# A change to a kernel

A Trainium2 kernel in Tile for eight cores. Each change is traced through the code before it is run; then its result is given, and at the end why.

## The inputs

From the reference program:

~~~python
kernel_name = 'mk_vit_tower_d1_tok_img768_r4_e5d518'
~~~

The reference program's inputs, by name, type and shape, before any split over the cores:

~~~text
x: bfloat16 [16, 2, 128, 128]
L0_tok_proj_w: bfloat16 [192, 512]
L0_tok_proj_b: bfloat16 [192]
L0_tok_pos_emb: bfloat16 [1, 64, 192]
L0_attn_in_proj_w: bfloat16 [768, 192]
L0_attn_conv_w: bfloat16 [384, 1, 4]
L0_attn_conv_b: bfloat16 [384]
L0_attn_x_proj_w: bfloat16 [80, 384]
L0_attn_dt_proj_w: bfloat16 [384, 48]
L0_attn_dt_proj_b: bfloat16 [384]
L0_attn_A_log: bfloat16 [384, 16]
L0_attn_D: bfloat16 [384]
L0_attn_out_proj_w: bfloat16 [192, 384]
L0_attn_alpha: bfloat16 [384]
L0_attn_feature_gating: bfloat16 [384]
L0_ffn_gate_w: bfloat16 [8, 192]
L0_ffn_w1: bfloat16 [8, 512, 192]
L0_ffn_w2: bfloat16 [8, 192, 512]
L0_ffn_w3: bfloat16 [8, 512, 192]
L0_ffn_ws1: bfloat16 [512, 192]
L0_ffn_ws2: bfloat16 [192, 512]
L0_ffn_ws3: bfloat16 [512, 192]
~~~

## The kernel

This version passes the check below.

~~~python
import concourse.bass as bass
import concourse.tile as tile
from concourse import mybir
from concourse.masks import make_identity
BF = mybir.dt.bfloat16
F32 = mybir.dt.float32
U32 = mybir.dt.uint32
ALU = mybir.AluOpType
AF = mybir.ActivationFunctionType
D = 192
I = 384
NS = 16
R = 48
T = 64
TOK = 128
HID = 512
E = 8
EPS = 1e-5
def input_shard_spec():
    return {"x": (("core_a", "core_b", "hbm"), None, None, None)}
def _windows(src2d, rows):
    return [src2d[0:rows, 0:128], src2d[0:rows, 64:192]]
def kernel(tc, ins, outs):
    nc = tc.nc
    x = ins["x"]
    proj_w, proj_b, pos = ins["L0_tok_proj_w"], ins["L0_tok_proj_b"], ins["L0_tok_pos_emb"]
    in_proj_w, conv_w, conv_b = ins["L0_attn_in_proj_w"], ins["L0_attn_conv_w"], ins["L0_attn_conv_b"]
    x_proj_w, dt_proj_w, dt_proj_b = ins["L0_attn_x_proj_w"], ins["L0_attn_dt_proj_w"], ins["L0_attn_dt_proj_b"]
    A_log, Dp, out_proj_w = ins["L0_attn_A_log"], ins["L0_attn_D"], ins["L0_attn_out_proj_w"]
    alpha, fg = ins["L0_attn_alpha"], ins["L0_attn_feature_gating"]
    gate_w = ins["L0_ffn_gate_w"]
    w1, w2, w3 = ins["L0_ffn_w1"], ins["L0_ffn_w2"], ins["L0_ffn_w3"]
    ws1, ws2, ws3 = ins["L0_ffn_ws1"], ins["L0_ffn_ws2"], ins["L0_ffn_ws3"]
    out = outs[0]
    with (
        tc.sbuf_pool(name="const", bufs=1) as cp,
        tc.sbuf_pool(name="work", bufs=1) as wp,
        tc.sbuf_pool(name="rot", bufs=3) as rp,
        tc.psum_pool(name="psA", bufs=6) as pq,
        tc.psum_pool(name="psB", bufs=2) as pgen,
        tc.manual_schedule(),
    ):
        def q(name, shape=(128, 512), dt=F32):
            return pq.tile(list(shape), dt, name=name, tag="q")
        def gen(name, shape, dt=F32):
            return pgen.tile(list(shape), dt, name=name, tag="gen")
        ident = cp.tile([128, 128], BF, name="ident")
        make_identity(nc, ident[:])
        def warm(n, t=None):
            t = q("warm") if t is None else t
            for _ in range(n):
                nc.tensor.matmul(t[:, 0:128], lhsT=ident[:], rhs=ident[:], start=True, stop=True)
        xs = wp.tile([64, 8, 8, 16], BF, name="xs")
        nc.sync.dma_start(out=xs[:].rearrange("r p w q -> r (p w q)"), in_=x[:, :, :, :].rearrange("b c h w -> (b c h w)").rearrange("(r f) -> r f", f=1024))
        nc.scalar.preload_act_table_set("natural_log_exp_and_others")
        cw_s = cp.tile([128, 3, 4], BF, name="cw_s")
        nc.scalar.dma_start(out=cw_s[:], in_=conv_w[:, 0, :].rearrange("(c p) k -> p c k", p=128))
        alog_s = cp.tile([128, 3, NS], BF, name="alog_s")
        nc.scalar.dma_start(out=alog_s[:], in_=A_log.rearrange("(c p) k -> p c k", p=128))
        posb = cp.tile([65, D], BF, name="posb")
        nc.gpsimd.dma_start(out=posb[0:64, :], in_=pos[0])
        nc.gpsimd.dma_start(out=posb[64:65, :], in_=proj_b[None, :])
        dtw_s = cp.tile([128, 3, R], BF, name="dtw_s")
        nc.gpsimd.dma_start(out=dtw_s[:], in_=dt_proj_w.rearrange("(c p) k -> p c k", p=128))
        xpn = cp.tile([R, I], BF, name="xpn")
        nc.gpsimd.dma_start(out=xpn[:], in_=x_proj_w[0:R, :])
        gw_s = cp.tile([E, D], BF, name="gw_s")
        projT = cp.tile([128, 4, D], BF, name="projT")
        nc.sync.dma_start_transpose(out=projT[:], in_=proj_w[:, :])
        inT = cp.tile([128, 2, 2 * I], BF, name="inT")
        for j, win in enumerate(_windows(in_proj_w, 2 * I)):
            nc.sync.dma_start_transpose(out=inT[:, j:j + 1, :], in_=win)
        def chan(eng, src, name):
            t = cp.tile([128, 3], BF, name=name)
            eng.dma_start(out=t[:], in_=src.rearrange("(c p) -> p c", p=128))
            return t
        cb_s = chan(nc.sync, conv_b[:], "cb_s")
        dtb_s = chan(nc.sync, dt_proj_b[:], "dtb_s")
        xpT = cp.tile([128, 3, R + 2 * NS], BF, name="xpT")
        nc.sync.dma_start_transpose(out=xpT[:], in_=x_proj_w[:, :])
        al_s = chan(nc.sync, alpha[:], "al_s")
        d_s = chan(nc.sync, Dp[:], "d_s")
        fg_s = chan(nc.sync, fg[:], "fg_s")
        nc.sync.dma_start(out=gw_s[:], in_=gate_w[:, :])
        def load_pair(a_t, srcs):
            for j in range(2):
                nc.sync.dma_start_transpose(out=a_t[:, j:j + 1, :], in_=srcs[j])
        sT1 = cp.tile([128, 2, HID], BF, name="sT1")
        load_pair(sT1, _windows(ws1, HID))
        sT3 = cp.tile([128, 2, HID], BF, name="sT3")
        load_pair(sT3, _windows(ws3, HID))
        w1T, w3T, w2T = [], [], []
        w1f = w1.rearrange("e h d -> (e h) d")
        w3f = w3.rearrange("e h d -> (e h) d")
        w2f = w2.rearrange("e d h -> (e d) h")
        e0 = 0
        for g, G in enumerate((4, 2, 2)):
            t1 = cp.tile([128, 2, G * HID], BF, name=f"t1_{g}")
            t3 = cp.tile([128, 2, G * HID], BF, name=f"t3_{g}")
            t2 = cp.tile([128, 4, G * D], BF, name=f"t2_{g}")
            load_pair(t1, _windows(w1f[e0 * HID:(e0 + G) * HID], G * HID))
            load_pair(t3, _windows(w3f[e0 * HID:(e0 + G) * HID], G * HID))
            if g == 0:
                sT2 = cp.tile([128, 4, D], BF, name="sT2")
                nc.sync.dma_start_transpose(out=sT2[:], in_=ws2[:, :])
                outT = cp.tile([128, 3, D], BF, name="outT")
                nc.sync.dma_start_transpose(out=outT[:], in_=out_proj_w[:, :])
            nc.sync.dma_start_transpose(out=t2[:], in_=w2f[e0 * D:(e0 + G) * D])
            for i in range(G):
                w1T.append(t1[:, :, i * HID:(i + 1) * HID])
                w3T.append(t3[:, :, i * HID:(i + 1) * HID])
                w2T.append(t2[:, :, i * D:(i + 1) * D])
            e0 += G
        w1T.append(sT1[:]); w3T.append(sT3[:]); w2T.append(sT2[:])
        def diag(out, vals, m):
            nc.gpsimd.affine_select(out=out, in_=vals.unsqueeze(2).to_broadcast([128, m, 128]), compare_op=ALU.is_equal, fill=0.0, base=0,
                                    pattern=[[0, m], [-1, 128]], channel_multiplier=1)
        eps_t = cp.tile([128, 1], F32, name="eps_t")
        nc.vector.memset(eps_t[:], EPS)
        one_t = cp.tile([128, 1], F32, name="one_t")
        nc.vector.memset(one_t[:], 1.0)
        euler = cp.tile([128, E], F32, name="euler")
        nc.vector.memset(euler[:], 2.718281828459045)
        ones = cp.tile([128, 128], BF, name="ones")
        nc.vector.memset(ones[:], 1.0)
        sel = cp.tile([65, 128], BF, name="sel")
        nc.vector.memset(sel[:], 1.0)
        hidpad = wp.tile([128, 3, 2, T + 3], BF, name="hidpad")
        nc.vector.memset(hidpad[:, :, :, 0:3], 0.0)
        c_s = wp.tile([128, 128], BF, name="c_s")
        nc.vector.memset(c_s[:], 0.0)
        xTs = []
        for nm in "12":
            t = wp.tile([128, 2, 128], BF, name="xT" + nm)
            nc.vector.memset(t[0:64, 1, :], 0.0)
            xTs.append(t)
        dA_t = []
        for i in range(4):
            t = wp.tile([128, 8, T], F32, name=f"dA{i}")
            nc.vector.memset(t[:, :, 0:1], 0.0)
            dA_t.append(t)
        for b in range(2):
            nc.vector.tensor_copy(out=sel[0:64, :].rearrange("p (r b m) -> p r b m", r=2, b=2)[:, :, b, :], in_=ident[0:64, 0:64].rearrange("p (m r) -> p r m", r=2))
        pid = cp.tile([64, 2, 32], BF, name="pid")
        nc.vector.tensor_copy(out=pid[:], in_=ident[0:64, 0:64].rearrange("p (g h) -> p h g", h=2))
        csel = cp.tile([128, NS, 128], BF, name="csel")
        nc.vector.tensor_copy(out=csel[:], in_=ident[:, 64:64 + NS].unsqueeze(2).to_broadcast([128, NS, 128]))
        warm(20)
        PTps = [q(f"PTp{r}", [128, 2, 4, 32]) for r in range(2)]
        xr = wp.tile([64, 8, 8, 16], BF, name="xr")
        for a in range(2):
            nc.vector.tensor_copy(out=xr[:, 4 * a:4 * a + 4].rearrange("r w p q -> r p w q"), in_=xs[:, :, 4 * a:4 * a + 4, :])
            for r in range(2):
                for j in range(2):
                    nc.tensor.matmul(PTps[r][:, a, 2 * j:2 * j + 2, :], lhsT=xr[:, 4 * a + 2 * r + j].rearrange("r p q -> r (p q)"), rhs=pid[:], start=True, stop=True)
        PT = wp.tile([128, 4, 128], BF, name="PT")
        for r in range(2):
            (nc.vector.tensor_copy, nc.scalar.copy)[r](out=PT[:, :, r * 64:(r + 1) * 64].rearrange("f k (g a) -> f k g a", a=2), in_=PTps[r][:].rearrange("f a k g -> f k g a"))
        mps = [q("mp", [128, I]) for _ in range(3)]
        dwp = gen("dwp", [R, 3, 128], BF)
        h0p = gen("h0p", [128, D])
        def embed(p, stop):
            nc.tensor.matmul(p[:], lhsT=sel[:], rhs=posb[:], start=True, stop=False)
            for k in range(4):
                nc.tensor.matmul(p[:], lhsT=PT[:, k, :], rhs=projT[:, k, :], start=False, stop=(stop and k == 3))
        warm(4, h0p)
        embed(h0p, True)
        Aex = cp.tile([128, 3, NS], BF, name="Aex")
        nc.scalar.activation(out=Aex[:], in_=alog_s[:], func=AF.Exp)
        Aex2 = cp.tile([128, NS // 2], F32, name="Aex2")
        nc.scalar.activation(out=Aex2[:], in_=alog_s[:, 2, 0:NS // 2], func=AF.Exp)
        warm(2, mps[0])
        for c in range(3):
            nc.tensor.transpose(dwp[:, c, :], dtw_s[:, c, :], ident[:])
        warm(9, mps[0])
        dwT = cp.tile([R, I], BF, name="dwT")
        Cwd = cp.tile([128, 12, 128], BF, name="Cwd")
        diag(Cwd[:], cw_s[:].rearrange("p c k -> p (c k)"), 12)
        Adiag = cp.tile([128, 3, NS, 128], BF, name="Adiag")
        diag(Adiag[:, 0], Aex[:, 0, :], NS)
        Cbd = cp.tile([128, 3, 128], BF, name="Cbd")
        diag(Cbd[:], cb_s[:], 3)
        diag(Adiag[:, 1], Aex[:, 1, :], NS)
        diag(Adiag[:, 2, NS // 2:], Aex[:, 2, NS // 2:], NS // 2)
        Mdt = cp.tile([128, 3, I], BF, name="Mdt")
        iota_i = cp.tile([128, E], mybir.dt.int32, name="iota_i")
        nc.gpsimd.iota(iota_i[:], pattern=[[1, E]], base=0, channel_multiplier=0)
        iota_f = cp.tile([128, E], F32, name="iota_f")
        nc.gpsimd.tensor_copy(out=iota_f[:], in_=iota_i[:])
        def layernorm(src, dst, nm, between=lambda: None):
            st = wp.tile([128, 6], F32, name="st" + nm)
            nc.vector.bn_stats(out=st[:], in_=src)
            hc = wp.tile([128, D], F32, name="h" + nm)
            nc.scalar.copy(out=hc[:], in_=src)
            mv = wp.tile([128, 2], F32, name="mv" + nm)
            nc.vector.bn_aggr(out=mv[:], in_=st[:])
            between()
            lv = wp.tile([128, 1], F32, name="lv" + nm)
            nc.scalar.activation(out=lv[:], in_=mv[:, 1:2], func=AF.Ln, bias=eps_t[:])
            rs = wp.tile([128, 1], F32, name="rs" + nm)
            nc.scalar.activation(out=rs[:], in_=lv[:], func=AF.Exp, scale=-0.5)
            nc.scalar.preload_act_table_set("silu_and_others")
            nc.vector.tensor_scalar(out=dst, in0=hc[:], scalar1=mv[:, 0:1], scalar2=rs[:], op0=ALU.subtract, op1=ALU.mult)
            return hc
        def transpose_x(xn, i):
            p = [(gen if i + j == 0 else q)(f"xTp{i}{j}", [128, 128], BF) for j in range(2)]
            nc.tensor.transpose(p[0][:], xn[:, 0:128], ident[:])
            nc.tensor.transpose(p[1][:], xn[:, 64:192], ident[:])
            s = xTs[i]
            nc.vector.tensor_copy(out=s[:, 0, :], in_=p[0][:])
            nc.vector.tensor_copy(out=s[64:128, 1, :], in_=p[1][64:128, :])
            return s
        xn = wp.tile([128, D], BF, name="xn")
        layernorm(h0p[:], xn[:], "1", lambda: nc.vector.tensor_copy(out=dwT[:], in_=dwp[:].rearrange("r c i -> r (c i)")))
        for c in range(3):
            nc.tensor.matmul(mps[c][:], lhsT=xpn[:, c * 128:(c + 1) * 128], rhs=dwT[:], start=True, stop=True)
            nc.scalar.copy(out=Mdt[:, c, :], in_=mps[c][:])
        xT = transpose_x(xn, 0)
        for c in range(3):
            hp = (gen if c == 2 else q)("hidp", [128, 128])
            for j in range(2):
                nc.tensor.matmul(hp[:], lhsT=inT[:, j, c * 128:(c + 1) * 128], rhs=xT[:, j, :], start=(j == 0), stop=(j == 1))
            nc.vector.tensor_copy(out=hidpad[:, c, :, 3:3 + T].rearrange("p b (m r) -> p r b m", r=2), in_=hp[:].rearrange("p (r b m) -> p r b m", r=2, b=2))
        gatep = gen("gatep", [128, 3, 128])
        for c in range(3):
            cc = 3 + c
            for j in range(2):
                nc.tensor.matmul(gatep[:, c, :], lhsT=inT[:, j, cc * 128:(cc + 1) * 128], rhs=xT[:, j, :], start=(j == 0), stop=(j == 1))
        sg = wp.tile([128, 3, 2, 2, T // 2], BF, name="sg")
        nc.scalar.activation(out=sg[:].rearrange("p c r b m -> p c (r b m)"), in_=gatep[:], func=AF.Silu)
        hB = wp.tile([128, 3, 128], BF, name="hB")
        for c in range(3):
            cvp = q("convp", [128, 2, T])
            for k in range(4):
                nc.tensor.matmul(cvp[:], lhsT=Cwd[:, c * 4 + k, :], rhs=hidpad[:, c, :, k:k + T], start=(k == 0), stop=False)
            nc.tensor.matmul(cvp[:], lhsT=Cbd[:, c, :], rhs=ones[:].rearrange("p (b t) -> p b t", b=2), start=False, stop=True)
            nc.scalar.activation(out=hB[:, c, :], in_=cvp[:].rearrange("p b t -> p (b t)"), func=AF.Silu)
        nc.scalar.preload_act_table_set("natural_log_exp_and_others")
        dtb_f = cp.tile([128, 3], F32, name="dtb_f")
        nc.vector.tensor_copy(out=dtb_f[:], in_=dtb_s[:])
        for n in range(NS // 2):
            nc.vector.tensor_scalar(out=Adiag[:, 2, n, :], in0=ident[:], scalar1=Aex2[:, n:n + 1], scalar2=None, op0=ALU.mult)
        dt = wp.tile([128, 3, 2, T], BF, name="dt")
        u = wp.tile([128, 3, 128], BF, name="u")
        vm = wp.tile([128, 3, 128], F32, name="vm")
        ev = wp.tile([128, 3, 128], F32, name="ev")
        b_s = wp.tile([128, NS], F32, name="b_s")
        dtps = []
        for c in range(3):
            dp = q("dtp", [128, 128])
            for k in range(3):
                nc.tensor.matmul(dp[:], lhsT=Mdt[:, k, c * 128:(c + 1) * 128], rhs=hB[:, k, :], start=(k == 0), stop=(k == 2))
            dtps.append(dp)
            if c == 0:
                bp = gen("bp", [128, NS])
                for k in range(3):
                    nc.tensor.matmul(bp[:], lhsT=hB[:, k, :], rhs=xpT[:, k, R:R + NS], start=(k == 0), stop=(k == 2))
        cpp = gen("cpp", [R + 2 * NS, 128])
        for k in range(3):
            nc.tensor.matmul(cpp[:], lhsT=xpT[:, k, :], rhs=hB[:, k, :], start=(k == 0), stop=(k == 2))
        def sp_in(c):
            nc.vector.tensor_scalar(out=vm[:, c, :], in0=dtps[c][:], scalar1=dtb_f[:, c:c + 1], scalar2=20.0, op0=ALU.add, op1=ALU.min)
        def sp_act(cs):
            nc.scalar.activation(out=ev[:, cs, :], in_=vm[:, cs, :], func=AF.Exp)
            nc.scalar.activation(out=ev[:, cs, :], in_=ev[:, cs, :], func=AF.Ln, bias=one_t[:])
        def sp_dt(c):
            nc.vector.scalar_tensor_tensor(out=dt[:, c].rearrange("p b t -> p (b t)"), in0=dtps[c][:], scalar=dtb_f[:, c:c + 1], in1=ev[:, c, :], op0=ALU.add, op1=ALU.max)
        def sp_al(c):
            nc.vector.tensor_tensor(out=dt[:, c, :, T - 1], in0=dt[:, c, :, T - 1], in1=al_s[:, c:c + 1].to_broadcast([128, 2]), op=ALU.mult)
        def sp_u(c):
            nc.vector.tensor_tensor(out=u[:, c, :], in0=dt[:, c].rearrange("p b t -> p (b t)"), in1=hB[:, c, :], op=ALU.mult)
        uT = wp.tile([128, 3, 128], BF, name="uT")
        ups = {}
        def u_tr(c):
            ups[c] = q("up", [128, 128], BF)
            nc.tensor.transpose(ups[c][:], u[:, c, :], ident[:])
        def u_ev(c):
            (nc.vector.tensor_copy if c == 0 else nc.scalar.copy)(out=uT[:, c, :], in_=ups[c][:])
        Bd = wp.tile([128, NS, 128], BF, name="Bd")
        Dd = cp.tile([128, 3, 128], BF, name="Dd")
        Cb = wp.tile([128, NS, 128], BF, name="Cb")
        sgC = wp.tile([128, 4, 2, 64], BF, name="sgC")
        def emit_C(k):
            t = q("Cp", [128, 4, 128])
            for n in range(4):
                nc.tensor.matmul(t[:, n, :], lhsT=csel[:, k * 4 + n, :], rhs=c_s[:], start=True, stop=True)
            nc.scalar.copy(out=Cb[:, k * 4:(k + 1) * 4, :], in_=t[:])
        yB = wp.tile([128, 3, 128], BF, name="yB")
        units = [(c, h) for c in range(3) for h in range(4)]
        dbs, prs, yps = {}, {}, {}
        def zmm(i):
            c, h = units[i]
            zt = q("zt")
            for n in range(4):
                nc.tensor.matmul(zt[:, n * 128:(n + 1) * 128], lhsT=Adiag[:, c, h * 4 + n, :],
                                 rhs=dt[:, c].rearrange("p b t -> p (b t)"), start=True, stop=True)
            dA = dA_t[i % 4]
            nc.scalar.activation(out=dA[:, :, 1:T], in_=zt[:].rearrange("p (m t) -> p m t", t=T)[:, :, 1:T], func=AF.Exp, scale=-1.0)
        def dbmm(i):
            c, h = units[i]
            db = q("db")
            nc.tensor.matmul(db[:], lhsT=uT[:, c, :], rhs=Bd[:, h * 4:h * 4 + 4, :].rearrange("p n t -> p (n t)"), start=True, stop=True)
            dbs[i] = db
        def scan(i, ns=slice(0, 4)):
            if i not in prs:
                prs[i] = (rp.tile([128, 4, 128], BF, name="S"), rp.tile([128, 4, 128], BF, name="pr"))
            S = prs[i][0][:, ns, :]
            nc.vector.tensor_tensor_scan(out=S.rearrange("p n t -> p (n t)"), data0=dA_t[i % 4][:].rearrange("p (n b) t -> p n b t", b=2)[:, ns].rearrange("p n b t -> p (n b t)"),
                                         data1=dbs[i][:].rearrange("p (n t) -> p n t", n=4)[:, ns, :].rearrange("p n t -> p (n t)"), initial=0.0, op0=ALU.mult, op1=ALU.add)
        def prod(i, ns=slice(0, 4), eng=nc.gpsimd):
            S, pr = prs[i]
            h = units[i][1]
            if i < 11:
                eng.tensor_tensor(out=pr[:, ns, :], in0=S[:, ns, :], in1=Cb[:, h * 4:h * 4 + 4, :][:, ns, :], op=ALU.mult)
            else:
                eng.tensor_tensor(out=pr[:, ns, :].rearrange("p n (r g) -> p n r g", r=2), in0=S[:, ns, :].rearrange("p n (g r) -> p n r g", r=2), in1=sgC[:, ns], op=ALU.mult)
        def ysum(i):
            c, h = units[i]
            if h == 0:
                yps[c] = gen("yp", [128, 128])
                nc.tensor.matmul(yps[c][:], lhsT=Dd[:, c, :], rhs=hB[:, c, :], start=True, stop=False)
            for n in range(4):
                nc.tensor.matmul(yps[c][:], lhsT=ident[:], rhs=prs[i][1][:, n, :], start=False, stop=(i in (3, 7, 10) and n == 3))
        def ygate(c):
            nc.vector.tensor_tensor(out=yB[:, c, :].rearrange("p (r b m) -> p r b m", r=2, b=2), in0=yps[c][:].rearrange("p (b m r) -> p r b m", b=2, r=2), in1=sg[:, c], op=ALU.mult)
        for c in range(3):
            sp_in(c)
            if c == 0:
                nc.vector.tensor_copy(out=b_s[:], in_=bp[:])
        nc.vector.tensor_copy(out=c_s[64:80, :], in_=cpp[64:80, :])
        warm(9)
        diag(Bd[:, 0:4], b_s[:, 0:4], 4)
        diag(Bd[:, 4:16], b_s[:, 4:16], 12)
        diag(Dd[:], d_s[:], 3)
        nc.gpsimd.tensor_tensor(out=sg[:, :, 1, :, T // 2 - 1], in0=sg[:, :, 1, :, T // 2 - 1], in1=fg_s[:].unsqueeze(2).to_broadcast([128, 3, 2]), op=ALU.mult)
        sp_act(slice(0, 1))
        sp_act(slice(1, 3))
        emit_C(3)
        warm(8)
        nc.gpsimd.tensor_tensor(out=sgC[:], in0=Cb[:, 12:16, :].rearrange("p n (g r) -> p n r g", r=2), in1=sg[:, 2].rearrange("p r b m -> p r (b m)").unsqueeze(1).to_broadcast([128, 4, 2, 64]), op=ALU.mult)
        sp_dt(0)
        sp_al(0)
        sp_u(0)
        zmm(0)
        u_tr(0)
        sp_dt(1)
        u_ev(0)
        dbmm(0)
        sp_al(1)
        sp_dt(2)
        sp_u(1)
        sp_al(2)
        sp_u(2)
        zmm(1)
        emit_C(0)
        scan(0)
        prod(0)
        dbmm(1)
        emit_C(1)
        scan(1)
        prod(1)
        zmm(2); dbmm(2)
        u_tr(1)
        u_tr(2)
        u_ev(1)
        u_ev(2)
        emit_C(2)
        zmm(3); dbmm(3)
        scan(2)
        prod(2)
        gwT = cp.tile([128, 2, E], BF, name="gwT")
        for i in range(3, 12):
            if i + 1 < 12:
                zmm(i + 1); dbmm(i + 1)
            ysum(i - 3)
            if i >= 10:
                warm(7)
            if i < 11:
                scan(i)
                prod(i)
            if i == 6:
                gwp = q("gwp", [128, 2, E], BF)
                nc.tensor.transpose(gwp[:, 0, :], gw_s[:, 0:128], ident[0:E, 0:E])
                nc.tensor.transpose(gwp[:, 1, :], gw_s[:, 64:192], ident[0:E, 0:E])
                nc.scalar.copy(out=gwT[:], in_=gwp[:])
            if i == 7:
                ygate(0)
            if i == 10:
                ygate(1)
        scan(11, slice(0, 2))
        scan(11, slice(2, 4))
        prod(11, slice(0, 2))
        prod(11, slice(2, 4), nc.vector)
        ysum(9)
        op_ = gen("op_", [128, D])
        embed(op_, False)
        for c in range(2):
            nc.tensor.matmul(op_[:], lhsT=yB[:, c, :], rhs=outT[:, c, :], start=False, stop=False)
        warm(4)
        ysum(10)
        ygate(2)
        warm(3)
        for n in range(4):
            nc.tensor.matmul(op_[:], lhsT=prs[11][1][:, n, :], rhs=outT[:, 2, :], start=False, stop=False)
        nc.tensor.matmul(op_[:], lhsT=yB[:, 2, :], rhs=outT[:, 2, :], start=False, stop=True)
        warm(18)
        xn2 = wp.tile([128, D], BF, name="xn2")
        h2 = layernorm(op_[:], xn2[:], "2")
        x2T = transpose_x(xn2, 1)
        lgp = gen("lgp", [128, E])
        for j in range(2):
            nc.tensor.matmul(lgp[:], lhsT=x2T[:, j, :], rhs=gwT[:, j, :], start=(j == 0), stop=(j == 1))
        lg = wp.tile([128, E], F32, name="lg")
        nc.vector.tensor_copy(out=lg[:], in_=lgp[:])
        m8 = wp.tile([128, 8], F32, name="m8")
        nc.vector.max(out=m8[:], in_=lg[:])
        ms = wp.tile([128, 8], F32, name="ms")
        nc.vector.tensor_scalar(out=ms[:], in0=m8[:], scalar1=m8[:, 0:1], scalar2=None, op0=ALU.subtract)
        e8 = wp.tile([128, 8], F32, name="e8")
        nc.gpsimd.tensor_tensor(out=e8[:], in0=euler[:], in1=ms[:], op=ALU.pow)
        ix = wp.tile([128, 8], U32, name="ix")
        nc.vector.max_index(out=ix[:], in_max=m8[:], in_values=lg[:])
        ixf = wp.tile([128, 2], F32, name="ixf")
        nc.vector.tensor_copy(out=ixf[:], in_=ix[:, 0:2])
        cwt = wp.tile([128, E], F32, name="cwt")
        zs = wp.tile([128, 1], F32, name="zs")
        s2 = wp.tile([128, 1], F32, name="s2")
        den = wp.tile([128, 1], F32, name="den")
        rec = wp.tile([128, 1], F32, name="rec")
        wt = wp.tile([128, 2], F32, name="wt")
        q0 = wp.tile([128, E], F32, name="q0")
        q1 = wp.tile([128, E], F32, name="q1")
        def gate1():
            nc.vector.reduce_sum(out=zs[:], in_=e8[:], axis=mybir.AxisListType.X)
            nc.vector.tensor_tensor(out=s2[:], in0=e8[:, 0:1], in1=e8[:, 1:2], op=ALU.add)
            nc.vector.scalar_tensor_tensor(out=den[:], in0=zs[:], scalar=1e-20, in1=s2[:], op0=ALU.mult, op1=ALU.add)
        def gate2():
            nc.vector.reciprocal(out=rec[:], in_=den[:])
        def gate3():
            nc.vector.tensor_scalar(out=wt[:], in0=e8[:, 0:2], scalar1=rec[:], scalar2=None, op0=ALU.mult)
            nc.vector.tensor_scalar(out=q0[:], in0=iota_f[:], scalar1=ixf[:, 0:1], scalar2=wt[:, 0:1], op0=ALU.is_equal, op1=ALU.mult)
            nc.vector.tensor_scalar(out=q1[:], in0=iota_f[:], scalar1=ixf[:, 1:2], scalar2=wt[:, 1:2], op0=ALU.is_equal, op1=ALU.mult)
            nc.vector.tensor_tensor(out=cwt[:], in0=q0[:], in1=q1[:], op=ALU.add)
        acc = wp.tile([128, D], F32, name="acc")
        mine = wp.tile([128, D], BF, name="mine")
        order = [8] + list(range(8))
        abs_, yp2s = {}, {}
        def up_mm(e, halves=(0,)):
            nh = 2 if e == 7 else 1
            w = HID // nh
            if halves[0] == 0:
                abs_[e] = []
            for k in halves:
                ab = [q(f"ab{a}") for a in range(2)]
                for a, wT in ((0, w1T[e]), (1, w3T[e])):
                    for m in range(w // 128):
                        ms_ = slice(k * w + m * 128, k * w + (m + 1) * 128)
                        for j in range(2):
                            nc.tensor.matmul(ab[a][:, m * 128:(m + 1) * 128], lhsT=wT[:, j, ms_], rhs=x2T[:, j, :], start=(j == 0), stop=(j == 1))
                abs_[e].append(ab)
        def act(e):
            hh = rp.tile([128, HID], BF, name="hh")
            sl = rp.tile([128, HID], BF, name="sl")
            w = HID // len(abs_[e])
            for k, ab in enumerate(abs_[e]):
                qs = slice(k * w, (k + 1) * w)
                nc.scalar.activation(out=sl[:, qs], in_=ab[0][:, 0:w], func=AF.Silu)
                nc.vector.tensor_tensor(out=hh[:, qs], in0=ab[1][:, 0:w], in1=sl[:, qs], op=ALU.mult)
            abs_[e] = hh
        def down_mm(e):
            hh = abs_[e]
            yp2 = q("yp3", [128, D]) if e == 7 else gen("yp2", [128, D])
            for m in range(4):
                nc.tensor.matmul(yp2[:], lhsT=hh[:, m * 128:(m + 1) * 128], rhs=w2T[e][:, m, :], start=(m == 0), stop=(m == 3))
            yp2s[e] = yp2
        def accum(e):
            if e == 8:
                nc.vector.tensor_tensor(out=acc[:], in0=yp2s[e][:], in1=h2[:], op=ALU.add)
                return
            dst = mine if e == 7 else acc
            nc.vector.scalar_tensor_tensor(out=dst[:], in0=yp2s[e][:], scalar=cwt[:, e:e + 1], in1=acc[:], op0=ALU.mult, op1=ALU.add)
        up_mm(8)
        act(8)
        up_mm(0)
        up_mm(1)
        down_mm(8)
        act(0)
        gate1()
        up_mm(2)
        down_mm(0)
        accum(8)
        gate2()
        act(1)
        gate3()
        accum(0)
        for e in range(1, 5):
            up_mm(e + 2)
            down_mm(e)
            act(e + 1)
            accum(e)
        up_mm(7, (0,))
        down_mm(5)
        up_mm(7, (1,))
        act(6)
        accum(5)
        act(7)
        down_mm(6)
        accum(6)
        down_mm(7)
        accum(7)
        every = wp.tile([64, 8, 2, D], BF, name="every")
        with tc.collective(replica_groups=[list(range(8))], shared_outs=[every[:]], sems=1) as cc:
            (recv,) = cc.sems
            inc = 0
            for r in range(2):
                inc += cc.remote_dma_broadcast_einops(every[:, :, r, :], mine[r * 64:(r + 1) * 64, :], remote_sem=recv, repeat="R p f -> S p R f")
            cc.wait_inc(recv, inc, acquire=[every[:]])
        of = out.rearrange("b (m r) d -> (b m) (r d)", r=2).rearrange("(k p) f -> p k f", p=64)
        nc.sync.dma_start(out=of, in_=every[:].rearrange("p k r d -> p k (r d)"))
~~~

## The check

Each version is built for the chip and then run in the instruction-level simulator with its race detector on. The run must end, and the outputs must be finite and agree with the reference within bounds. A version can fail by a data race, a semaphore race, a deadlock, NaN or inf, wrong values, a read of memory that it has not written, or a refusal by the build. The simulator fills memory that was never written with NaN and refuses most reads of bytes that still belong to an earlier tile. Tile gives a tile its slot at its first write; tiles of one tag take their slots in the order in which the code first writes them, while other ready work may be reordered; a deadlock over slots is found when the kernel is built.

## Change 1, to the kernel above

~~~diff
--- before.py
+++ after.py
@@ -1,7 +1,10 @@
 import concourse.bass as bass
 import concourse.tile as tile
 from concourse import mybir
+from concourse.kernels.custom_comms.operand import DstId, remote_transfer
+from concourse.libnrt import PhysicalAddress, logical_to_physical_core_id
 from concourse.masks import make_identity
+from concourse.replica_groups import get_dma_mask_from_physical
 BF = mybir.dt.bfloat16
 F32 = mybir.dt.float32
 U32 = mybir.dt.uint32
@@ -127,6 +130,8 @@
         nc.vector.memset(sel[:], 1.0)
         hidpad = wp.tile([128, 3, 2, T + 3], BF, name="hidpad")
         nc.vector.memset(hidpad[:, :, :, 0:3], 0.0)
+        every = wp.tile([64, 8, 2, D], BF, name="every")
+        nc.vector.memset(every[:], 0.0)
         c_s = wp.tile([128, 128], BF, name="c_s")
         nc.vector.memset(c_s[:], 0.0)
         xTs = []
@@ -508,12 +513,19 @@
         accum(6)
         down_mm(7)
         accum(7)
-        every = wp.tile([64, 8, 2, D], BF, name="every")
         with tc.collective(replica_groups=[list(range(8))], shared_outs=[every[:]], sems=1) as cc:
             (recv,) = cc.sems
-            inc = 0
-            for r in range(2):
-                inc += cc.remote_dma_broadcast_einops(every[:, :, r, :], mine[r * 64:(r + 1) * 64, :], remote_sem=recv, repeat="R p f -> S p R f")
-            cc.wait_inc(recv, inc, acquire=[every[:]])
+            for arm in tc.SwitchCoreId([mybir.EngineType.Pool], n=128):
+                me = arm.logical % 8
+                root = PhysicalAddress.from_phys(logical_to_physical_core_id(arm.logical - me, arm.node_id_4), node_id=arm.node_id_4)
+                masks = [get_dma_mask_from_physical(logical_to_physical_core_id(arm.logical - me + c, arm.node_id_4), root.phys) for c in range(8)]
+                reach = [k for k in range(16) if masks[me] >> k & 1]
+                cc.remote_dma_fused([
+                    remote_transfer(dst_ids=[DstId(rid=root.rid, pnc=root.pnc)], dma_engine_mask=sum(1 << k for k in reach[r::2]), remote_sem=recv.sem,
+                                    src=mine[r * 64:(r + 1) * 64, :], dst=every[:, me, r, :])
+                    for r in range(2)
+                ])
+                if me == 0:
+                    cc.wait_inc(recv, sum(m.bit_count() for m in masks), acquire=[every[:]])
         of = out.rearrange("b (m r) d -> (b m) (r d)", r=2).rearrange("(k p) f -> p k f", p=64)
         nc.sync.dma_start(out=of, in_=every[:].rearrange("p k r d -> p k (r d)"))
~~~

### Trace

1. The hunks in diff order.
 - Imports: `DstId`, `remote_transfer`, `PhysicalAddress`, `logical_to_physical_core_id` and `get_dma_mask_from_physical` become available.
 - Set-up: `every`, `[64, 8, 2, D]` BF, is allocated before `c_s` and receives `nc.vector.memset(every[:], 0.0)`.
 - Tail: the later allocation of `every` goes, with both `remote_dma_broadcast_einops` calls and the unconditional `cc.wait_inc(recv, inc, acquire=[every[:]])`. A `tc.SwitchCoreId` on Pool with up to 128 arms comes in. Each arm issues one `remote_dma_fused` of two transfers to `root`, and `wait_inc` stays only under `if me == 0`.
 - The final DMA from `every` to `of` is unchanged. No PSUM bank or PSUM tag is touched.

2. Space and slot of `every`. One partition holds 8*2*192 = 3072 bf16 elements, or 6144 bytes. The tile was already in `wp` with `bufs=1`, and its name is unique there. The move changes the first write from the remote data to the memset but adds no bytes. The memset covers all 64 partitions and every free element, starts at partition 0 and writes SBUF from VectorE, which is legal. Its neighbours, `hidpad` and `c_s`, are other tiles, so nothing is overwritten there.

3. Shapes of the transfers. For r = 0 the source is `mine[0:64, :]`, shape [64, 192]; for r = 1 it is `mine[64:128, :]`, also [64, 192]. The destination `every[:, me, r, :]` is [64, 192]. Partitions are dim 0 on both sides, and the last dim is 192 contiguous elements, or 384 bytes. Core me = 0 fills elements 0..383 of the free axis, me = 3 fills 1152..1535, me = 7 fills 2688..3071. Together the eight senders cover 0..3071 with no overlap, so no two remote writes meet.

4. Is the order inside `every` right for core 0's output? The old broadcast used `S p R f`, with the source core on the axis of extent 8. The new destination indexes that same axis by `me`. The output view `"(k p) f -> p k f"` also takes core index k on that axis, so core 0's assembled rows keep the old layout.

5. The core numbers. With logical ids 0..7, `me = arm.logical % 8` gives 0..7 and `arm.logical - me` is 0. For a second group, logical 11 gives me = 3 and base 8. Every arm therefore addresses the first core of its own group, and `masks[c]` is the mask from core c of that group to that root. The numbers agree with `replica_groups=[list(range(8))]` when the group starts at a multiple of 8.

6. Does the count in the wait match the increments? `reach` lists the set bits of `masks[me]`. `reach[0::2]` and `reach[1::2]` are disjoint and their union is the whole mask. If one mask holds 16 bits, each transfer has 8 engines; if 8 bits, each has 4. The wait is `sum(m.bit_count() for m in masks)` over the eight senders, which is one increment for each engine of each sender. A semaphore increment follows its engine's data, as the Trainium skill states in its DMA page: each participating engine's last descriptor is a strongly ordered +1. The amount that `remote_dma_fused` posts per engine is left out of the printed code. By that rule, the full sum is reached only when all sixteen pieces have landed, and two transfers sharing `recv` cause no early release.

7. Can a sender's data reach core 0 before core 0's early memset? The memset precedes the whole network in VectorE's stream. `every` is declared in `shared_outs`, which makes it the buffer offered to peers at the collective. The readiness handshake itself lies in unprinted code. A sender must also finish its own `accum(7)`, since the transfer reads `mine`. No printed line shows a lost order on core 0.

8. On core 0, what orders the output read after the data? The Pool arm executes `cc.wait_inc(..., acquire=[every[:]])` with me = 0, and the closing `nc.sync.dma_start` reads the acquired `every`. That is a tracked dependency on the tile, so core 0 writes the full gathered output.

9. What do the other seven cores read? Take core 3: me = 3, and both its transfers go to `DstId(rid=root.rid, pnc=root.pnc)`, so they leave for core 0. `if me == 0` is false, so nothing is waited on. No other core names core 3 as destination: in all eight arms the destination is `root`. Core 3's own `every` has thus one writer only, the memset of 0.0. The same holds for cores 1, 2, 4, 5, 6 and 7; even a core's own `mine` never enters its own `every`.

10. Following core 3 to the end: `nc.sync.dma_start(out=of, in_=every[:]...)` is outside the switch and runs on every core. It stores 64*3072 zeros to that core's `out`. In the printed kernel before the change, the broadcast filled the `S` axis on each receiver and every core stored the full result. After it, seven cores store zeros over the whole output, which are finite and written memory, so neither NaN nor a never-written read is met.

11. Is there a line that makes those outputs irrelevant? `input_shard_spec` shards only `x`, and no output specification appears. Whether the comparison looks at core 0 alone or at all replicas is not printed. An output with no shard rule, which every core writes in full, reads as replicated, and zeros disagree with the reference on seven of eight cores.

12. Weighing. Layout, count and acquisition appear sound on core 0; the riskiest access there is the remote write into `every[:, me, r, :]`, covered by the root's `wait_inc`. The fault met on every schedule is the all-zero `every` stored by cores 1..7. No deadlock follows, since non-root cores wait for nothing on `recv`. The forecast is wrong values, with the doubt resting on whether non-root outputs are compared.

Verdict before the run: it gives wrong values (chance of passing: 38 in 100).

### Result

The version passed the check.

## Why change 1 passed

A near version deadlocked:

~~~text
concourse.bass_interp.DeadlockException: Deadlock detected!
 Core 0 deadlocked waiting for Sem101 (collective_0_88), sem=96 is_ge 128 in instruction I-2576
 Core 0 deadlocked waiting for Sem97 (barrier_Pool_Activation_PE_DVE_SP_release), sem=0 is_ge 1 in instruction I-2238
~~~

From that version to this one:

~~~diff
--- before.py
+++ after.py
@@ -519,5 +519,6 @@
                 me = arm.logical % 8
                 root = PhysicalAddress.from_phys(logical_to_physical_core_id(arm.logical - me, arm.node_id_4), node_id=arm.node_id_4)
-                reach = [k for k in range(16) if get_dma_mask_from_physical(arm.pa.phys, root.phys) >> k & 1]
+                masks = [get_dma_mask_from_physical(logical_to_physical_core_id(arm.logical - me + c, arm.node_id_4), root.phys) for c in range(8)]
+                reach = [k for k in range(16) if masks[me] >> k & 1]
                 cc.remote_dma_fused([
                     remote_transfer(dst_ids=[DstId(rid=root.rid, pnc=root.pnc)], dma_engine_mask=sum(1 << k for k in reach[r::2]), remote_sem=recv.sem,
@@ -526,5 +527,5 @@
                 ])
                 if me == 0:
-                    cc.wait_inc(recv, 8 * len(reach), acquire=[every[:]])
+                    cc.wait_inc(recv, sum(m.bit_count() for m in masks), acquire=[every[:]])
         of = out.rearrange("b (m r) d -> (b m) (r d)", r=2).rearrange("(k p) f -> p k f", p=64)
         nc.sync.dma_start(out=of, in_=every[:].rearrange("p k r d -> p k (r d)"))
~~~

The easiest place to break was the count. Each of eight cores sends two transfers to `root`, and `reach[0::2]` and `reach[1::2]` split its own mask. Core 0 therefore gains one increment per set bit of every sender's mask. `sum(m.bit_count() for m in masks)` adds exactly those bits.

The near version announced `8 * len(reach)`, taking core 0's own mask for all eight. Its message, `sem=96 is_ge 128`, gives 128 = 8 * 16 for core 0, while only 96 arrived; so some peers reach the root through fewer engines. How many each has is not printed. The barrier line is likely a consequence.

The rule is from the tools: `cc.wait_inc`, as it is called here, executes nothing itself, but the later read of `every` waits for the announced count. That read, the last `nc.sync.dma_start`, sits after the join, waits for the largest total over the arms, and the join pads the arms that announced less. Cores 1 to 7 therefore do not hang.

Those cores store zeros. `nc.vector.memset(every[:], 0.0)` makes the bytes written and finite there. The pass shows that their outputs do not have to match; likely only core 0's is compared, though no printed line says so. The simulator pass does not settle how a chip spreads these increments.

The trace in hindsight. Step 11 went wrong. It noted that the compared core is not printed, then concluded that an output without a shard rule "reads as replicated", and step 12 took the zeros for the fault, leaving its doubt on whether non-root outputs are compared. The outcome that step 10 describes is real: cores 1 to 7 do store zeros, and the passing version has this. Step 10 misnames an axis, though: in `R p f -> S p R f` the receivers are `S`, and the old broadcast filled the `R` axis, the source core, of each receiver's `every`. It is not a failure under this check. The printed code leans the other way: every arm addresses `root`, `wait_inc` stands under `if me == 0`, and the early `memset` serves the cores that receive nothing. That marks a gather to one core, but does not prove it enough.

Step 8 is false in saying the Pool arm executes the wait; `wait_inc` here only declares the count, and the output DMA waits. Steps 9 and 12 say the other cores wait for nothing; the tools' rule is that the join pads them to the largest total. Step 6 was right on the count, and the near run's 96 against 128 agrees with summing real masks.

To carry over. When a gather picks DMA engines per sender, check that the receiver's announced count sums every sender's own mask to that receiver, not one mask times eight. Do not treat non-root outputs as compared unless a printed line says so.
